# A change to a kernel

A Trainium2 kernel in Tile for eight cores. Each change is traced through the code before it is run; then its result is given, and at the end why.

## The inputs

From the reference program:

~~~python
kernel_name = 'mk_conv_seq_d2_conv_nchw512_r4_beae93'
~~~

The reference program's inputs, by name, type and shape, before any split over the cores:

~~~text
x: bfloat16 [16, 128, 32, 32]
L0_conv_norm_w: bfloat16 [128]
L0_conv_norm_b: bfloat16 [128]
L0_conv_qkv_w: bfloat16 [384, 128]
L0_conv_qkv_b: bfloat16 [384]
L0_conv_proj_w: bfloat16 [128, 128]
L0_conv_proj_b: bfloat16 [128]
L1_conv_norm1_w: bfloat16 [1, 128, 1, 1]
L1_conv_conv_w: bfloat16 [128, 128]
L1_conv_conv_b: bfloat16 [128]
L1_conv_norm2_w: bfloat16 [1, 128, 1, 1]
L1_conv_ffn_w1: bfloat16 [512, 128]
L1_conv_ffn_b1: bfloat16 [512]
L1_conv_ffn_w2: bfloat16 [128, 512]
L1_conv_ffn_b2: bfloat16 [128]
~~~

## The kernel

This version passes the check below.

~~~python
import concourse.bass as bass
import concourse.tile as tile
from concourse import mybir
from concourse.libnrt import (
    PhysicalAddress,
    get_dma_mask_from_physical,
    logical_to_physical_core_id,
)
F32 = mybir.dt.float32
BF16 = mybir.dt.bfloat16
I32 = mybir.dt.int32
ACTF = mybir.ActivationFunctionType
ALU = mybir.AluOpType
ET = mybir.EngineType
C = 128
L = 1024
NIMG = 2
BLOCKS = [(0, 0, 512), (0, 512, 512), (1, 0, 512), (1, 512, 256), (1, 768, 256)]
NB = len(BLOCKS)
LAG = 2
UG = 3
TAIL = [3, 2, 0, 4, 2, 3, 4, 2, 4, 3, 4, 2, 3, 1, 4, 0, 3, 4, 4, 2, 3, 1, 4, 2, 3, 4, 4, 3, 4]
SAFE = 82944.0
def input_shard_spec():
    return {"x": (("core_a", "core_b", "hbm"), None, None, None)}
def kernel(tc, ins, outs):
    nc = tc.nc
    ins = {k: v[tuple(slice(None) for _ in v.shape)] for k, v in ins.items()}
    out = outs[0][:, :, :, :]
    out_v = out.rearrange("(r i) c h w -> i c r (h w)", i=NIMG)
    x_v = ins["x"].rearrange("i c h w -> i c (h w)")
    from contextlib import ExitStack
    with ExitStack() as es:
        cst = es.enter_context(tc.tile_pool(name="cst", bufs=1))
        stg = es.enter_context(tc.tile_pool(name="stg", bufs=1))
        ppool = es.enter_context(tc.tile_pool(name="pp", bufs=6))
        wk = es.enter_context(tc.tile_pool(name="wk", bufs=2))
        wl = es.enter_context(tc.tile_pool(name="wl", bufs=1))
        fb = es.enter_context(tc.tile_pool(name="fb", bufs=2))
        ps_s = es.enter_context(
            tc.tile_pool(name="ps_s", bufs=2, space=bass.MemoryType.PSUM)
        )
        ps_m = es.enter_context(
            tc.tile_pool(name="ps_m", bufs=2, space=bass.MemoryType.PSUM)
        )
        def misc(shape=(C, 512), dt=F32):
            return ps_m.tile(list(shape), dt, name="misc", tag="m")
        def stile():
            return ps_s.tile([C, UG * 512], F32, name="sps", tag="s")
        recv = [stg.tile([C, 8, w], BF16, name=f"recv{b}") for b, (_, _, w) in enumerate(BLOCKS)]
        ysb = [stg.tile([C, w], BF16, name=f"ysb{b}") for b, (_, _, w) in enumerate(BLOCKS)]
        cc = es.enter_context(
            tc.collective(
                replica_groups=[list(range(8))],
                shared_outs=[r[:] for r in recv],
                sems=NB,
            )
        )
        ms = tc.manual_schedule(engines={ET.PE, ET.Activation, ET.DVE, ET.Pool})
        es.enter_context(ms)
        xs = [cst.tile([C, L], BF16, name=f"x{i}") for i in range(NIMG)]
        nc.sync.dma_start(out=xs[0][:, 0:512], in_=x_v[0, :, 0:512])
        nc.scalar.dma_start(out=xs[0][:, 512:1024], in_=x_v[0, :, 512:1024])
        qw_nat = cst.tile([C, 3, C], BF16, name="qw_nat")
        nc.sync.dma_start(
            out=qw_nat[:], in_=ins["L0_conv_qkv_w"].rearrange("(t p) c -> p t c", p=C)
        )
        NV = 7
        vecs = cst.tile([NV, C], BF16, name="vecs")
        vec_srcs = [
            ins["L0_conv_norm_w"],
            ins["L0_conv_norm_b"],
            ins["L0_conv_proj_b"],
            ins["L1_conv_conv_b"],
            ins["L1_conv_ffn_b2"],
            ins["L1_conv_norm1_w"].rearrange("a c h w -> (a c h w)"),
            ins["L1_conv_norm2_w"].rearrange("a c h w -> (a c h w)"),
        ]
        qb_row = cst.tile([1, 3 * C], BF16, name="qb_row")
        b1_row = cst.tile([1, 4 * C], BF16, name="b1_row")
        nc.scalar.dma_start(out=vecs[0:1, :], in_=vec_srcs[0][None, :])
        nc.sync.dma_start(out=vecs[1:2, :], in_=vec_srcs[1][None, :])
        nc.scalar.dma_start(out=qb_row[:], in_=ins["L0_conv_qkv_b"][None, :])
        nc.scalar.preload_act_table_set("exp_and_others")
        nc.sync.dma_start(out=xs[1][:], in_=x_v[1])
        for i in range(2, 7):
            nc.sync.dma_start(out=vecs[i : i + 1, :], in_=vec_srcs[i][None, :])
        nc.sync.dma_start(out=b1_row[:], in_=ins["L1_conv_ffn_b1"][None, :])
        pw_nat = cst.tile([C, C], BF16, name="pw_nat")
        nc.sync.dma_start(out=pw_nat[:], in_=ins["L0_conv_proj_w"])
        cw_nat = cst.tile([C, C], BF16, name="cw_nat")
        nc.sync.dma_start(out=cw_nat[:], in_=ins["L1_conv_conv_w"])
        w1_nat = cst.tile([C, 4, C], BF16, name="w1_nat")
        nc.sync.dma_start(
            out=w1_nat[:], in_=ins["L1_conv_ffn_w1"].rearrange("(t p) c -> p t c", p=C)
        )
        w2_nat = cst.tile([C, 4 * C], BF16, name="w2_nat")
        nc.sync.dma_start(out=w2_nat[:], in_=ins["L1_conv_ffn_w2"])
        ident = cst.tile([C, C], BF16, name="ident")
        identf = cst.tile([C, C], F32, name="identf")
        nc.gpsimd.memset(identf[:], 0.0)
        nc.gpsimd.affine_select(
            out=identf[:], in_=identf[:], compare_op=ALU.not_equal, fill=1.0, base=0,
            pattern=[[-1, C]], channel_multiplier=1,
        )
        neg_half = cst.tile([C, 8], F32, name="neg_half")
        nc.gpsimd.memset(neg_half[:], -0.5)
        vT = [cst.tile([C, 8, 8, 32], BF16, name=f"vT{i}") for i in range(NIMG)]
        pw_pad = cst.tile([C, 8, 32], BF16, name="pw_pad")
        mneg = cst.tile([C, 8, 8, 32], BF16, name="mneg")
        nc.gpsimd.memset(vT[0][:, :, :, 16:32], 1.0)
        nc.gpsimd.memset(pw_pad[:], 0.0)
        ones_b = cst.tile([C, C], BF16, name="ones_b")
        nc.vector.memset(ones_b[:], 1.0)
        ones_r = cst.tile([1, 512], BF16, name="ones_r")
        nc.vector.memset(ones_r[:], 1.0)
        mean_col = cst.tile([C, 1], BF16, name="mean_col")
        nc.vector.memset(mean_col[:], 1.0 / C)
        wqT = cst.tile([C, 8, 32], BF16, name="wqT")
        wkT = cst.tile([C, 8, 32], BF16, name="wkT")
        wvT = cst.tile([C, 8, 16], BF16, name="wvT")
        nc.vector.memset(wqT[:], 0.0)
        nc.vector.memset(wkT[:], 0.0)
        brow = cst.tile([1, 3, 8, 32], BF16, name="brow")
        nc.vector.memset(brow[:], 0.0)
        nc.vector.memset(brow[:, 1, :, 16:17], 1.0)
        nc.vector.tensor_copy(ident[:], identf[:])
        gsum = cst.tile([C, 32], F32, name="gsum")
        nc.vector.tensor_reduce(
            out=gsum[:], in_=identf[:].rearrange("p (g k) -> p g k", k=4),
            axis=mybir.AxisListType.X, op=ALU.add,
        )
        gmat = cst.tile([C, 32, 4], F32, name="gmat")
        nc.vector.tensor_scalar(
            out=gmat[:], in0=gsum[:, :, None].to_broadcast([C, 32, 4]),
            scalar1=0.25, scalar2=None, op0=ALU.mult,
        )
        hid = [cst.tile([C, L], BF16, name=f"hid{i}") for i in range(NIMG)]
        qT = [[cst.tile([C, L], BF16, name=f"q{i}{g}") for g in range(2)] for i in range(NIMG)]
        kT = [[cst.tile([C, L], BF16, name=f"k{i}{g}") for g in range(2)] for i in range(NIMG)]
        vcol = cst.tile([C, NV], F32, name="vcol")
        bcol = cst.tile([C, 6], F32, name="bcol")
        bvb = cst.tile([C, 2], BF16, name="bvb")
        pbias = cst.tile([C, 1], F32, name="pbias")
        pwT = cst.tile([C, 2, C], BF16, name="pwT")
        cwT = cst.tile([C, C], BF16, name="cwT")
        w1T = cst.tile([C, 4 * C], BF16, name="w1T")
        w2T = cst.tile([C, 4, C], BF16, name="w2T")
        dsel = cst.tile([C, 4], F32, name="dsel")
        hsel = cst.tile([C, 4], BF16, name="hsel")
        hselh = cst.tile([C, 4], F32, name="hselh")
        NW, NBB, PB, CB, B2, N1W, N2W = range(7)
        gnt = {}
        def gn_stats(i, h):
            if h == 0:
                gnt[i] = cst.tile([C, 2, 6], F32, name=f"bnst{i}")
            nc.vector.bn_stats(
                out=gnt[i][:, h, :], in_=xs[i][:, 512 * h : 512 * h + 512]
            )
        def gn_mm(i):
            st = gnt[i]
            mv = wk.tile([C, 2], F32, name="mv", tag="mv")
            nc.vector.bn_aggr(out=mv[:], in_=st[:].rearrange("p a b -> p (a b)"))
            st2 = wk.tile([C, 2], F32, name="st2", tag="st2")
            nc.vector.tensor_copy(st2[:, 0:1], mv[:, 0:1])
            nc.vector.scalar_tensor_tensor(
                out=st2[:, 1:2], in0=mv[:, 0:1], scalar=mv[:, 0:1], in1=mv[:, 1:2],
                op0=ALU.mult, op1=ALU.add,
            )
            gps = misc((C, 2))
            nc.tensor.matmul(
                gps[:], lhsT=gmat[:].rearrange("p g k -> p (g k)"), rhs=st2[:],
                start=True, stop=True,
            )
            gm = wk.tile([C, 4], F32, name="gm", tag="gm")
            nc.vector.tensor_copy(gm[:, 0:2], gps[:])
            nc.vector.scalar_tensor_tensor(
                out=gm[:, 2:3], in0=gm[:, 0:1], scalar=gm[:, 0:1], in1=gm[:, 1:2],
                op0=ALU.mult, op1=ALU.subtract,
            )
            nc.vector.tensor_scalar(
                out=gm[:, 2:3], in0=gm[:, 2:3], scalar1=-1.0, scalar2=1e-5,
                op0=ALU.mult, op1=ALU.add,
            )
            rs = wk.tile([C, 3], F32, name="rs", tag="rs")
            nc.gpsimd.tensor_tensor(
                out=rs[:, 0:1], in0=gm[:, 2:3], in1=neg_half[:, 0:1], op=ALU.pow
            )
            gnt[i] = (gm, rs)
        def gn_scale(i):
            gm, rs = gnt[i]
            nc.vector.tensor_tensor(
                out=rs[:, 1:2], in0=rs[:, 0:1], in1=vcol[:, NW : NW + 1], op=ALU.mult
            )
            nc.vector.scalar_tensor_tensor(
                out=rs[:, 2:3], in0=gm[:, 0:1], scalar=rs[:, 1:2],
                in1=vcol[:, NBB : NBB + 1], op0=ALU.mult, op1=ALU.subtract,
            )
            for h in range(2):
                nc.vector.tensor_scalar(
                    out=hid[i][:, 512 * h : 512 * h + 512],
                    in0=xs[i][:, 512 * h : 512 * h + 512],
                    scalar1=rs[:, 1:2], scalar2=rs[:, 2:3],
                    op0=ALU.mult, op1=ALU.subtract,
                )
        def qk_mm(dst_ps, i, s, g, c0, n):
            w = (wqT, wkT)[s]
            nc.tensor.matmul(
                dst_ps,
                lhsT=w[:, 4 * g : 4 * g + 4, :].rearrange("c h k -> c (h k)"),
                rhs=hid[i][:, c0 : c0 + n],
                start=True, stop=True,
            )
        def qk_evac(src_ps, i, s, g, c0, n, act=False):
            dst = (qT, kT)[s][i][g][:, c0 : c0 + n]
            bias = bcol[:, 2 * s + g : 2 * s + g + 1]
            if act:
                nc.scalar.activation(out=dst, in_=src_ps, func=ACTF.Identity, bias=bias)
            else:
                nc.vector.tensor_scalar(
                    out=dst, in0=src_ps, scalar1=bias, scalar2=None, op0=ALU.add,
                )
        gn_stats(0, 0)
        gn_stats(0, 1)
        gn_mm(0)
        tp = misc((C, 3, C), BF16)
        for t in range(3):
            nc.tensor.transpose(tp[:, t, :], qw_nat[:, t, :], ident[:])
        tpv = tp[:].rearrange("c t (a) -> c (t a)").rearrange("c (h k) -> c h k", k=48)
        sa = stile()
        vps = sa[:, 0:16].bitcast(BF16)
        nc.tensor.transpose(vps[:, 0:2], vecs[0:2, :], ident[0:2, 0:2])
        nc.vector.tensor_copy(vcol[:, 0:2], vps[:, 0:2])
        qbv = qb_row[:].rearrange("p (h k) -> p h k", k=48)
        for s in range(3):
            nc.vector.tensor_copy(brow[:, s, :, 0:16], qbv[:, :, 16 * s : 16 * s + 16])
        nc.vector.tensor_copy(wqT[:, :, 0:16], tpv[:, :, 0:16])
        nc.vector.tensor_copy(wkT[:, :, 0:16], tpv[:, :, 16:32])
        for s in range(3):
            for g in range(2):
                nc.tensor.matmul(
                    sa[:, 512 + 2 * s + g : 512 + 2 * s + g + 1],
                    lhsT=brow[:, s, 4 * g : 4 * g + 4, :].rearrange("p h k -> p (h k)"),
                    rhs=ones_b[0:1, 0:1],
                    start=True, stop=True,
                )
        gn_scale(0)
        nc.vector.tensor_copy(bcol[:], sa[:, 512:518])
        sb = stile()
        qk_mm(sb[:, 0:512], 0, 0, 0, 0, 512)
        qk_mm(sb[:, 512:1024], 0, 1, 0, 0, 512)
        qk_evac(sb[:, 0:256], 0, 0, 0, 0, 256, act=True)
        qk_evac(sb[:, 256:512], 0, 0, 0, 256, 256)
        qk_evac(sb[:, 512:768], 0, 1, 0, 0, 256, act=True)
        qk_evac(sb[:, 768:1024], 0, 1, 0, 256, 256)
        nc.vector.tensor_copy(wvT[:], tpv[:, :, 32:48])
        def f_qk(i, s, g, h):
            ps = misc()
            qk_mm(ps[:], i, s, g, 512 * h, 512)
            qk_evac(ps[:], i, s, g, 512 * h, 512)
        def f_v(i, half):
            ps = misc()
            for t in range(4):
                nc.tensor.matmul(
                    ps[:, 128 * t : 128 * t + 128],
                    lhsT=hid[i][:, 128 * (4 * half + t) : 128 * (4 * half + t) + 128],
                    rhs=wvT[:].rearrange("c h k -> c (h k)"),
                    start=True, stop=True,
                )
            nc.vector.tensor_copy(
                vT[i][:, 4 * half : 4 * half + 4, :, 0:16],
                ps[:].rearrange("p (s h k) -> p s h k", s=4, h=8),
            )
        flag = [cst.tile([1, 1], I32, name=f"flag{i}") for i in range(NIMG)]
        sqt = {}
        def f_square(i, s, g):
            src = (qT, kT)[s][i][g]
            t = wk.tile([C, L], BF16, name="sq", tag=f"sq{s}{g}", bufs=1)
            nc.vector.tensor_tensor(out=t[:], in0=src[:], in1=src[:], op=ALU.mult)
            sqt[(i, s, g)] = t
        def f_norms(i):
            ps = misc((C, 2, 2, 8, 4))
            for s in range(2):
                for g in range(2):
                    for t in range(8):
                        nc.tensor.matmul(
                            ps[:, s, g, t, :],
                            lhsT=sqt[(i, s, g)][:, 128 * t : 128 * t + 128],
                            rhs=hsel[:], start=True, stop=True,
                        )
            mx = wk.tile([C, 2], F32, name="nmx", tag="nmx")
            nc.vector.tensor_reduce(
                out=mx[:], in_=ps[:].rearrange("p s g t k -> p s (g t k)"),
                axis=mybir.AxisListType.X, op=ALU.max,
            )
            return mx
        def f_flag(i, mx):
            ps = misc((1, 2, C))
            for s in range(2):
                nc.tensor.matmul(
                    ps[:, s, :], lhsT=mx[:, s : s + 1], rhs=identf[:],
                    start=True, stop=True,
                )
            m2 = wk.tile([1, 4], F32, name="m2", tag="m2")
            nc.vector.tensor_reduce(
                out=m2[:, 0:2], in_=ps[:], axis=mybir.AxisListType.X, op=ALU.max,
            )
            nc.vector.tensor_tensor(
                out=m2[:, 2:3], in0=m2[:, 0:1], in1=m2[:, 1:2], op=ALU.mult
            )
            nc.vector.tensor_scalar(
                out=flag[i][:], in0=m2[:, 2:3], scalar1=SAFE, scalar2=None, op0=ALU.is_le,
            )
        def gen_pro0():
            f_v(0, 0)
            yield 1
            f_qk(0, 1, 0, 1)
            yield 1
            f_v(0, 1)
            yield 1
            f_qk(0, 0, 1, 0)
            yield 1
            f_qk(0, 1, 1, 0)
            nc.vector.tensor_reduce(
                out=hselh[:], in_=identf[:].rearrange("p (j k) -> p j k", k=32),
                axis=mybir.AxisListType.X, op=ALU.add,
            )
            nc.vector.tensor_copy(
                dsel[:], identf[:].rearrange("p (j k) -> p j k", k=32)[:, :, 16]
            )
            yield 1
            f_qk(0, 1, 1, 1)
            f_square(0, 1, 0)
            yield 1
            f_qk(0, 0, 0, 1)
            f_square(0, 1, 1)
            yield 1
            f_qk(0, 0, 1, 1)
            f_square(0, 0, 0)
            f_square(0, 0, 1)
            nc.vector.tensor_copy(hsel[:], hselh[:])
            yield 2
            mx = f_norms(0)
            yield 1
            f_flag(0, mx)
            yield 1
        def gen_w():
            vp = misc((C, 16), BF16)
            nc.tensor.transpose(vp[:, 0:NV], vecs[0:NV, :], ident[0:NV, 0:NV])
            nc.vector.tensor_copy(vcol[:, 2:NV], vp[:, 2:NV])
            nc.vector.tensor_copy(
                pw_pad[:, :, 0:16], pw_nat[:].rearrange("o (h k) -> o h k", k=16)
            )
            yield 1
            pp = misc((C, 2, C), BF16)
            for g in range(2):
                nc.tensor.transpose(
                    pp[:, g, :],
                    pw_pad[:, 4 * g : 4 * g + 4, :].rearrange("o h k -> o (h k)"),
                    ident[:],
                )
            nc.vector.tensor_copy(pwT[:], pp[:])
            nc.vector.tensor_copy(bvb[:], bcol[:, 4:6])
            yield 2
            pb = misc((C, 1))
            for g in range(2):
                nc.tensor.matmul(
                    pb[:], lhsT=pwT[:, g, :], rhs=bvb[:, g : g + 1],
                    start=(g == 0), stop=(g == 1),
                )
            nc.vector.tensor_tensor(
                out=pbias[:], in0=pb[:], in1=vcol[:, PB : PB + 1], op=ALU.add
            )
            yield 1
            cp = misc((C, C), BF16)
            nc.tensor.transpose(cp[:], cw_nat[:], ident[:])
            nc.vector.tensor_copy(cwT[:], cp[:])
            yield 1
            wp = misc((C, 4, C), BF16)
            for t in range(4):
                nc.tensor.transpose(wp[:, t, :], w1_nat[:, t, :], ident[:])
            nc.vector.tensor_scalar(
                out=w1T[:], in0=wp[:].rearrange("c t h -> c (t h)"),
                scalar1=vcol[:, N2W : N2W + 1], scalar2=None, op0=ALU.mult,
            )
            yield 1
            wp2 = misc((C, 4, C), BF16)
            for t in range(4):
                nc.tensor.transpose(wp2[:, t, :], w2_nat[:, C * t : C * t + C], ident[:])
            nc.vector.tensor_copy(w2T[:], wp2[:])
            yield 1
        def gen_img1():
            nc.gpsimd.memset(vT[1][:, :, :, 16:32], 1.0)
            nc.gpsimd.memset(mneg[:], 0.0)
            gn_stats(1, 0)
            gn_stats(1, 1)
            yield 1
            gn_mm(1)
            yield 2
            gn_scale(1)
            yield 2
            for g in range(2):
                for s in range(2):
                    for h in range(2):
                        f_qk(1, s, g, h)
                        yield 1
                    f_square(1, s, g)
                f_v(1, g)
                yield 1
            yield 1
            mx = f_norms(1)
            yield 2
            f_flag(1, mx)
            yield 1
        def put_max(i):
            mxs = fb.tile([C, 8, 8], F32, name="mxs", tag="mxs", bufs=1)
            for g in range(2):
                for j in range(4):
                    rows = slice(32 * j, 32 * j + 32)
                    for tt in range(8):
                        sp = stile()
                        for h in range(2):
                            nc.tensor.matmul(
                                sp[:, 512 * h : 512 * h + 512],
                                lhsT=qT[i][g][rows, 128 * tt : 128 * tt + 128],
                                rhs=kT[i][g][rows, 512 * h : 512 * h + 512],
                                start=True, stop=True,
                            )
                        hd = 4 * g + j
                        nc.vector.tensor_reduce(
                            out=mxs[:, tt, hd : hd + 1], in_=sp[:, 0:1024],
                            axis=mybir.AxisListType.X, op=ALU.max,
                        )
            nc.vector.tensor_scalar(
                out=mneg[:, :, :, 16], in0=mxs[:], scalar1=-1.0, scalar2=None,
                op0=ALU.mult,
            )
            for g in range(2):
                sp = stile()
                for tt in range(8):
                    nc.tensor.matmul(
                        sp[:, 128 * tt : 128 * tt + 128],
                        lhsT=mneg[:, tt, 4 * g : 4 * g + 4, :].rearrange("p h k -> p (h k)"),
                        rhs=ident[:], start=True, stop=True,
                    )
                nc.vector.tensor_tensor(
                    out=qT[i][g][:], in0=sp[:, 0:1024], in1=qT[i][g][:], op=ALU.add
                )
        an_t = {}
        def gen_norm(b, g, pv):
            w = BLOCKS[b][2]
            nt = w // C
            pvs = wk.tile([C, 512], F32, name="pvs", tag="pvs")
            nc.vector.tensor_copy(pvs[:, 0:w], pv[:, 0:w])
            yield 1
            dps = misc((C, 4, 4))
            for t in range(nt):
                nc.tensor.matmul(
                    dps[:, t, :], lhsT=pvs[:, C * t : C * t + C], rhs=dsel[:],
                    start=True, stop=True,
                )
            rt = wk.tile([C, 4, 4], F32, name="rt", tag="rt")
            nc.vector.reciprocal(rt[:, 0:nt], dps[:, 0:nt])
            rx = wk.tile([C, 4, 4, 32], F32, name="rx", tag="rx")
            nc.gpsimd.tensor_copy(
                rx[:, 0:nt], rt[:, 0:nt, :, None].to_broadcast([C, nt, 4, 32])
            )
            yield 2
            rb = misc()
            for t in range(nt):
                nc.tensor.matmul(
                    rb[:, C * t : C * t + C],
                    lhsT=rx[:, t].rearrange("p j k -> p (j k)"),
                    rhs=identf[:], start=True, stop=True,
                )
            an = wk.tile([C, 512], BF16, name=f"an{g}", tag=f"an{g}")
            nc.vector.tensor_tensor(
                out=an[:, 0:w], in0=pvs[:, 0:w], in1=rb[:, 0:w], op=ALU.mult
            )
            an_t[(b, g)] = an
            yield 2
        def rms(b, src, nm, wcol=None):
            w = BLOCKS[b][2]
            nt = w // C
            sq = wk.tile([C, 512], BF16, name="rsq", tag="rsq")
            nc.vector.tensor_tensor(out=sq[:, 0:w], in0=src[:], in1=src[:], op=ALU.mult)
            yield 2
            mp = misc((C, 4))
            for t in range(nt):
                nc.tensor.matmul(
                    mp[:, t : t + 1], lhsT=sq[:, C * t : C * t + C], rhs=mean_col[:],
                    start=True, stop=True,
                )
            me = wk.tile([C, 4], F32, name="me", tag="me")
            nc.vector.tensor_scalar(
                out=me[:, 0:nt], in0=mp[:, 0:nt], scalar1=1e-8, scalar2=None, op0=ALU.add
            )
            rr = wk.tile([C, 4], BF16, name="rr", tag="rr")
            nc.gpsimd.tensor_tensor(
                out=rr[:, 0:nt], in0=me[:, 0:nt], in1=neg_half[:, 0:nt], op=ALU.pow
            )
            yield 3
            rb = misc()
            for t in range(nt):
                nc.tensor.matmul(
                    rb[:, C * t : C * t + C],
                    lhsT=rr[:, t : t + 1].to_broadcast([C, C]),
                    rhs=ident[:], start=True, stop=True,
                )
            xn = wl.tile([C, w], BF16, name=f"xn{nm}{b}")
            if wcol is None:
                nc.vector.tensor_tensor(out=xn[:], in0=src[:], in1=rb[:, 0:w], op=ALU.mult)
            else:
                nc.vector.scalar_tensor_tensor(
                    out=xn[:], in0=src[:], scalar=wcol, in1=rb[:, 0:w],
                    op0=ALU.mult, op1=ALU.mult,
                )
            rms_out[(b, nm)] = xn
        rms_out = {}
        def gen_l1(b):
            i, t0, w = BLOCKS[b]
            pp = misc()
            for g in range(2):
                nc.tensor.matmul(
                    pp[:, 0:w], lhsT=pwT[:, g, :], rhs=an_t[(b, g)][:, 0:w],
                    start=(g == 0), stop=(g == 1),
                )
            x1 = wl.tile([C, w], F32, name=f"x1{b}")
            nc.vector.scalar_tensor_tensor(
                out=x1[:], in0=pp[:, 0:w], scalar=pbias[:], in1=xs[i][:, t0 : t0 + w],
                op0=ALU.add, op1=ALU.add,
            )
            yield from rms(b, x1, "a", vcol[:, N1W : N1W + 1])
            yield "gate"
            h1 = wl.tile([C, w], BF16, name=f"h1{b}")
            nc.scalar.activation(out=h1[:], in_=rms_out[(b, "a")][:], func=ACTF.Gelu)
            yield 1
            cp = misc()
            nc.tensor.matmul(cp[:, 0:w], lhsT=cwT[:], rhs=h1[:], start=True, stop=True)
            x2 = wl.tile([C, w], F32, name=f"x2{b}")
            nc.vector.scalar_tensor_tensor(
                out=x2[:], in0=cp[:, 0:w], scalar=vcol[:, CB : CB + 1], in1=x1[:],
                op0=ALU.add, op1=ALU.add,
            )
            yield from rms(b, x2, "b")
            yield "gate"
            xn2 = rms_out[(b, "b")]
            h2 = wl.tile([C, 4, w], BF16, name=f"h2{b}")
            per = UG * 512 // w
            for t0_ in range(0, 4, per):
                n = min(per, 4 - t0_)
                fp = stile()
                for t in range(n):
                    o = fp[:, w * t : w * t + w]
                    nc.tensor.matmul(
                        o, lhsT=b1_row[:, C * (t0_ + t) : C * (t0_ + t) + C],
                        rhs=ones_r[:, 0:w], start=True, stop=False,
                    )
                    nc.tensor.matmul(
                        o, lhsT=w1T[:, C * (t0_ + t) : C * (t0_ + t) + C], rhs=xn2[:],
                        start=False, stop=True,
                    )
                nc.scalar.activation(
                    out=h2[:, t0_ : t0_ + n, :].rearrange("p t w -> p (t w)"),
                    in_=fp[:, 0 : n * w], func=ACTF.Gelu,
                )
            yield 2
            yp = misc()
            for t in range(4):
                nc.tensor.matmul(
                    yp[:, 0:w], lhsT=w2T[:, t, :], rhs=h2[:, t, :],
                    start=(t == 0), stop=(t == 3),
                )
            nc.vector.scalar_tensor_tensor(
                out=ysb[b][:], in0=yp[:, 0:w], scalar=vcol[:, B2 : B2 + 1], in1=x2[:],
                op0=ALU.add, op1=ALU.add,
            )
            send(b)
        def send(b):
            i, t0, w = BLOCKS[b]
            cols = slice(t0, t0 + w)
            for arm in tc.SwitchCoreId([ET.Pool, ET.SP]):
                rank = arm.logical % 8
                base = arm.logical - rank
                phys = [
                    logical_to_physical_core_id(base + r, arm.node_id_4)
                    for r in range(8)
                ]
                me = arm.pa.phys
                if rank == 0:
                    cc.wait_entry_barrier(synchronizes=[recv[b][:]])
                    nc.sync.dma_start(out=out_v[i, :, 0, cols], in_=ysb[b][:])
                    total = sum(
                        get_dma_mask_from_physical(phys[r], me).bit_count()
                        for r in range(1, 8)
                    )
                    cc.wait_inc(cc.sems[b], total, acquire=[recv[b][:]])
                    nc.sync.dma_start(
                        out=out_v[i, :, 1:8, cols], in_=recv[b][:, 1:8, :]
                    )
                else:
                    pa = PhysicalAddress.from_phys(phys[0], node_id=arm.node_id_4)
                    cc.remote_dma(
                        recv[b][:, rank, :], ysb[b][:],
                        remote_sem=cc.sems[b], pid=pa.pnc, routing_id=pa.rid,
                        dma_engine_mask=get_dma_mask_from_physical(me, phys[0]),
                    )
        def warm_up(sp, cols):
            nc.tensor.matmul(
                sp[:, 0:cols], lhsT=ones_b[:], rhs=kT[0][0][:, 0:cols],
                start=True, stop=True,
            )
        units = [
            (b, g, sg, j)
            for b in range(NB) for g in range(2)
            for sg in range(8 * BLOCKS[b][2] // 512) for j in range(4)
        ]
        groups = [units[n : n + UG] for n in range(0, len(units), UG)]
        NS = len(groups)
        ptiles = {}
        pvt = {}
        last_step = {}
        for n, grp in enumerate(groups):
            for u in grp:
                last_step[u[0]] = n
        def emit_s(n, pt=None, warm=0):
            sp = stile()
            if warm:
                warm_up(sp, warm)
            for u, (b, g, sg, j) in enumerate(groups[n]):
                i, t0, w = BLOCKS[b]
                for k in range(512 // w):
                    st = sg * (512 // w) + k
                    nc.tensor.matmul(
                        sp[:, 512 * u + w * k : 512 * u + w * k + w],
                        lhsT=kT[i][g][32 * j : 32 * j + 32, 128 * st : 128 * st + 128],
                        rhs=qT[i][g][32 * j : 32 * j + 32, t0 : t0 + w],
                        start=True, stop=True,
                    )
            if pt is None:
                pt = ppool.tile([C, UG * 512], BF16, name="pt", tag="pt")
            w = 512 * len(groups[n])
            nc.scalar.activation(
                out=pt[:, 0:w], in_=sp[:, 0:w], func=ACTF.Exp, scale=0.25
            )
            return pt
        def emit_pv(n, pt):
            for u, (b, g, sg, j) in enumerate(groups[n]):
                i, t0, w = BLOCKS[b]
                if (b, g) not in pvt:
                    pvt[(b, g)] = misc()
                pv = pvt[(b, g)]
                for k in range(512 // w):
                    st = sg * (512 // w) + k
                    nc.tensor.matmul(
                        pv[32 * j : 32 * j + 32, 0:w],
                        lhsT=vT[i][:, st, 4 * g + j, :],
                        rhs=pt[:, 512 * u + w * k : 512 * u + w * k + w],
                        start=(st == 0), stop=(st == 7),
                        skip_group_check=True,
                    )
                    if (st, j) == (7, 3):
                        post.append((b, g, pv))
        post = []
        fill = {}
        gated = {}
        def add(name, gen, n, prio):
            fill[name] = [gen, n, prio]
        def run(name, n):
            f = fill[name]
            r = next(f[0], "end")
            if r == "end":
                del fill[name]
            elif r == "gate":
                gated[name] = fill.pop(name)
            else:
                f[1] = n + r
            return r
        def open_gate(name, n):
            f = gated.pop(name)
            f[1] = n
            f[2] = 30 + name
            fill[name] = f
        def chain(b, g, pv):
            yield from gen_norm(b, g, pv)
            if g == 1:
                yield from gen_l1(b)
        def do_post(n):
            while post:
                b, g, pv = post.pop(0)
                name = b if g == 1 else (b, 0)
                add(name, chain(b, g, pv), n, -1)
                run(name, n)
                if g == 1:
                    fill[name][2] = b
        def fillers(n, k):
            for _ in range(k):
                ready = [(f[2], f[1], nm) for nm, f in fill.items() if f[1] <= n]
                if not ready:
                    return
                nm = min(ready, key=lambda r: r[0:2])[2]
                run(nm, n)
        G0 = 11
        G1 = 39
        MID = 62
        add("pro0", gen_pro0(), 0, -2)
        for n in range(NS):
            ptiles[n] = emit_s(n, warm=512 if n > 2 else 0)
            if n >= LAG:
                emit_pv(n - LAG, ptiles.pop(n - LAG))
            nb = len(post)
            do_post(n)
            if not nb:
                fillers(n, 1 if n else 2)
            if n == 4:
                add("w", gen_w(), n, 20)
            if n == 12:
                add("i1", gen_img1(), n, -0.5)
            if n == G0:
                safe = nc.values_load(
                    flag[0][:], engines=[ET.PE, ET.DVE, ET.Activation],
                    min_val=0, max_val=1,
                    skip_runtime_bounds_check_because="result of a comparison",
                )
                with tc.If(safe == 0, preferred_fallthrough_block=False):
                    put_max(0)
                    for r in range(G0 + 1):
                        if r in ptiles:
                            emit_s(r, ptiles[r])
                        else:
                            pt = fb.tile([C, UG * 512], BF16, name="rpt", tag="rpt")
                            emit_s(r, pt)
                            emit_pv(r, pt)
            if n == G1:
                assert "i1" not in fill
                safe = nc.values_load(
                    flag[1][:], engines=[ET.PE, ET.DVE],
                    min_val=0, max_val=1,
                    skip_runtime_bounds_check_because="result of a comparison",
                )
                with tc.If(safe == 0, preferred_fallthrough_block=False):
                    put_max(1)
            if n == MID:
                for nm in sorted(gated):
                    open_gate(nm, n)
                    run(nm, n)
        for n in range(NS - LAG, NS):
            emit_pv(n, ptiles.pop(n))
        do_post(NS)
        for nm in [z for z in fill if isinstance(z, tuple)]:
            while nm in fill:
                run(nm, NS)
        for b in TAIL:
            if b in gated:
                open_gate(b, NS)
            run(b, NS)
        assert not fill and not gated, (list(fill), list(gated))
~~~

## The check

Each version is built for the chip and then run in the instruction-level simulator with its race detector on. The run must end, and the outputs must be finite and agree with the reference within bounds. A version can fail by a data race, a semaphore race, a deadlock, NaN or inf, wrong values, a read of memory that it has not written, or a refusal by the build. The simulator fills memory that was never written with NaN and refuses most reads of bytes that still belong to an earlier tile. Tile gives a tile its slot at its first write; tiles of one tag take their slots in the order in which the code first writes them, while other ready work may be reordered; a deadlock over slots is found when the kernel is built.

## Change 1, to the kernel above

~~~diff
--- before.py
+++ after.py
@@ -20,6 +20,7 @@
 LAG = 2
 UG = 3
 TAIL = [3, 2, 0, 4, 2, 3, 4, 2, 4, 3, 4, 2, 3, 1, 4, 0, 3, 4, 4, 2, 3, 1, 4, 2, 3, 4, 4, 3, 4]
+WARM = (4, 12)
 SAFE = 82944.0
 def input_shard_spec():
     return {"x": (("core_a", "core_b", "hbm"), None, None, None)}
@@ -107,11 +108,14 @@
         nc.gpsimd.memset(neg_half[:], -0.5)
         vT = [cst.tile([C, 8, 8, 32], BF16, name=f"vT{i}") for i in range(NIMG)]
         pw_pad = cst.tile([C, 8, 32], BF16, name="pw_pad")
-        mneg = cst.tile([C, 8, 8, 32], BF16, name="mneg")
+        mneg = cst.tile([C, 4, 4, 32], BF16, name="mneg")
         nc.gpsimd.memset(vT[0][:, :, :, 16:32], 1.0)
+        nc.gpsimd.memset(mneg[:], 0.0)
         nc.gpsimd.memset(pw_pad[:], 0.0)
         ones_b = cst.tile([C, C], BF16, name="ones_b")
         nc.vector.memset(ones_b[:], 1.0)
+        junk = cst.tile([C, 512], BF16, name="junk")
+        nc.vector.memset(junk[:], 0.0)
         ones_r = cst.tile([1, 512], BF16, name="ones_r")
         nc.vector.memset(ones_r[:], 1.0)
         mean_col = cst.tile([C, 1], BF16, name="mean_col")
@@ -146,7 +150,7 @@
         cwT = cst.tile([C, C], BF16, name="cwT")
         w1T = cst.tile([C, 4 * C], BF16, name="w1T")
         w2T = cst.tile([C, 4, C], BF16, name="w2T")
-        dsel = cst.tile([C, 4], F32, name="dsel")
+        dsel = cst.tile([C, 4], BF16, name="dsel")
         hsel = cst.tile([C, 4], BF16, name="hsel")
         hselh = cst.tile([C, 4], F32, name="hselh")
         NW, NBB, PB, CB, B2, N1W, N2W = range(7)
@@ -167,6 +171,9 @@
                 out=st2[:, 1:2], in0=mv[:, 0:1], scalar=mv[:, 0:1], in1=mv[:, 1:2],
                 op0=ALU.mult, op1=ALU.add,
             )
+            gnt[i] = st2
+        def gn_mm2(i):
+            st2 = gnt[i]
             gps = misc((C, 2))
             nc.tensor.matmul(
                 gps[:], lhsT=gmat[:].rearrange("p g k -> p (g k)"), rhs=st2[:],
@@ -220,9 +227,20 @@
                 nc.vector.tensor_scalar(
                     out=dst, in0=src_ps, scalar1=bias, scalar2=None, op0=ALU.add,
                 )
+        def warm_up(sp, cols):
+            nc.tensor.matmul(
+                sp[:, 0:cols], lhsT=ones_b[:], rhs=junk[:, 0:cols],
+                start=True, stop=True,
+            )
+        wt = stile()
+        for r in range(10):
+            warm_up(wt, 256)
         gn_stats(0, 0)
         gn_stats(0, 1)
         gn_mm(0)
+        gn_mm2(0)
+        for r in range(WARM[0]):
+            warm_up(wt, 128)
         tp = misc((C, 3, C), BF16)
         for t in range(3):
             nc.tensor.transpose(tp[:, t, :], qw_nat[:, t, :], ident[:])
@@ -244,6 +262,8 @@
                     rhs=ones_b[0:1, 0:1],
                     start=True, stop=True,
                 )
+        for r in range(WARM[1]):
+            warm_up(wt, 128)
         gn_scale(0)
         nc.vector.tensor_copy(bcol[:], sa[:, 512:518])
         sb = stile()
@@ -254,6 +274,14 @@
         qk_evac(sb[:, 512:768], 0, 1, 0, 0, 256, act=True)
         qk_evac(sb[:, 768:1024], 0, 1, 0, 256, 256)
         nc.vector.tensor_copy(wvT[:], tpv[:, :, 32:48])
+        nc.vector.tensor_reduce(
+            out=hselh[:], in_=identf[:].rearrange("p (j k) -> p j k", k=32),
+            axis=mybir.AxisListType.X, op=ALU.add,
+        )
+        nc.vector.tensor_copy(hsel[:], hselh[:])
+        nc.vector.tensor_copy(
+            dsel[:], identf[:].rearrange("p (j k) -> p j k", k=32)[:, :, 16]
+        )
         def f_qk(i, s, g, h):
             ps = misc()
             qk_mm(ps[:], i, s, g, 512 * h, 512)
@@ -271,34 +299,45 @@
                 vT[i][:, 4 * half : 4 * half + 4, :, 0:16],
                 ps[:].rearrange("p (s h k) -> p s h k", s=4, h=8),
             )
-        flag = [cst.tile([1, 1], I32, name=f"flag{i}") for i in range(NIMG)]
+        flag = [cst.tile([1, 1], I32, name=f"flag{i}") for i in range(NIMG + 1)]
+        nmx = [cst.tile([C, 2, 2, 2], F32, name=f"nmx{i}") for i in range(NIMG)]
         sqt = {}
-        def f_square(i, s, g):
+        def f_square(i, s, g, h):
+            if (i, s, g) not in sqt:
+                sqt[(i, s, g)] = wk.tile([C, L], BF16, name="sq", tag=f"sq{s}{g}", bufs=1)
+            cols = slice(512 * h, 512 * h + 512)
             src = (qT, kT)[s][i][g]
-            t = wk.tile([C, L], BF16, name="sq", tag=f"sq{s}{g}", bufs=1)
-            nc.vector.tensor_tensor(out=t[:], in0=src[:], in1=src[:], op=ALU.mult)
-            sqt[(i, s, g)] = t
-        def f_norms(i):
-            ps = misc((C, 2, 2, 8, 4))
-            for s in range(2):
-                for g in range(2):
-                    for t in range(8):
-                        nc.tensor.matmul(
-                            ps[:, s, g, t, :],
-                            lhsT=sqt[(i, s, g)][:, 128 * t : 128 * t + 128],
-                            rhs=hsel[:], start=True, stop=True,
-                        )
-            mx = wk.tile([C, 2], F32, name="nmx", tag="nmx")
-            nc.vector.tensor_reduce(
-                out=mx[:], in_=ps[:].rearrange("p s g t k -> p s (g t k)"),
-                axis=mybir.AxisListType.X, op=ALU.max,
-            )
-            return mx
-        def f_flag(i, mx):
+            nc.vector.tensor_tensor(
+                out=sqt[(i, s, g)][:, cols], in0=src[:, cols], in1=src[:, cols],
+                op=ALU.mult,
+            )
+        def f_norm(i, parts):
+            ps = misc((C, len(parts), 4, 4))
+            for n_, (s, g, h) in enumerate(parts):
+                for t in range(4):
+                    c0 = 512 * h + 128 * t
+                    nc.tensor.matmul(
+                        ps[:, n_, t, :], lhsT=sqt[(i, s, g)][:, c0 : c0 + 128],
+                        rhs=hsel[:], start=True, stop=True,
+                    )
+            for n_, (s, g, h) in enumerate(parts):
+                nc.vector.tensor_reduce(
+                    out=nmx[i][:, s, g, h : h + 1],
+                    in_=ps[:, n_].rearrange("p t k -> p (t k)"),
+                    axis=mybir.AxisListType.X, op=ALU.max,
+                )
+        def f_flag1(parts):
+            mc = wk.tile([C, 2], BF16, name="mc", tag="mc")
+            for s, ap in enumerate(parts):
+                nc.vector.tensor_reduce(
+                    out=mc[:, s : s + 1], in_=ap, axis=mybir.AxisListType.X, op=ALU.max
+                )
+            return mc
+        def f_flag2(fl, mc):
             ps = misc((1, 2, C))
             for s in range(2):
                 nc.tensor.matmul(
-                    ps[:, s, :], lhsT=mx[:, s : s + 1], rhs=identf[:],
+                    ps[:, s, :], lhsT=mc[:, s : s + 1], rhs=ident[:],
                     start=True, stop=True,
                 )
             m2 = wk.tile([1, 4], F32, name="m2", tag="m2")
@@ -309,41 +348,45 @@
                 out=m2[:, 2:3], in0=m2[:, 0:1], in1=m2[:, 1:2], op=ALU.mult
             )
             nc.vector.tensor_scalar(
-                out=flag[i][:], in0=m2[:, 2:3], scalar1=SAFE, scalar2=None, op0=ALU.is_le,
-            )
+                out=fl[:], in0=m2[:, 2:3], scalar1=SAFE, scalar2=None, op0=ALU.is_le,
+            )
+        def all_norms(i):
+            return [nmx[i][:, s].rearrange("p g h -> p (g h)") for s in range(2)]
         def gen_pro0():
             f_v(0, 0)
-            yield 1
+            yield 0
             f_qk(0, 1, 0, 1)
+            f_square(0, 0, 0, 0)
+            f_square(0, 1, 0, 0)
+            f_square(0, 1, 0, 1)
+            yield 1
+            f_qk(0, 0, 1, 0)
+            yield 1
+            f_qk(0, 1, 1, 0)
+            yield 1
+            f_norm(0, [(0, 0, 0), (1, 0, 0), (1, 0, 1)])
+            mc = f_flag1([nmx[0][:, 0, 0, 0:1], nmx[0][:, 1, 0, :]])
+            yield 1
+            f_qk(0, 1, 1, 1)
+            f_flag2(flag[2], mc)
             yield 1
             f_v(0, 1)
-            yield 1
-            f_qk(0, 0, 1, 0)
-            yield 1
-            f_qk(0, 1, 1, 0)
-            nc.vector.tensor_reduce(
-                out=hselh[:], in_=identf[:].rearrange("p (j k) -> p j k", k=32),
-                axis=mybir.AxisListType.X, op=ALU.add,
-            )
-            nc.vector.tensor_copy(
-                dsel[:], identf[:].rearrange("p (j k) -> p j k", k=32)[:, :, 16]
-            )
-            yield 1
-            f_qk(0, 1, 1, 1)
-            f_square(0, 1, 0)
+            f_square(0, 1, 1, 0)
+            f_square(0, 1, 1, 1)
             yield 1
             f_qk(0, 0, 0, 1)
-            f_square(0, 1, 1)
-            yield 1
+            yield 0
             f_qk(0, 0, 1, 1)
-            f_square(0, 0, 0)
-            f_square(0, 0, 1)
-            nc.vector.tensor_copy(hsel[:], hselh[:])
-            yield 2
-            mx = f_norms(0)
-            yield 1
-            f_flag(0, mx)
-            yield 1
+            yield 1
+            f_norm(0, [(1, 1, 0), (1, 1, 1)])
+            f_square(0, 0, 0, 1)
+            f_square(0, 0, 1, 0)
+            f_square(0, 0, 1, 1)
+            yield 1
+            f_norm(0, [(0, 0, 1), (0, 1, 0), (0, 1, 1)])
+            mc = f_flag1(all_norms(0))
+            yield 1
+            f_flag2(flag[0], mc)
         def gen_w():
             vp = misc((C, 16), BF16)
             nc.tensor.transpose(vp[:, 0:NV], vecs[0:NV, :], ident[0:NV, 0:NV])
@@ -391,11 +434,12 @@
             yield 1
         def gen_img1():
             nc.gpsimd.memset(vT[1][:, :, :, 16:32], 1.0)
-            nc.gpsimd.memset(mneg[:], 0.0)
             gn_stats(1, 0)
             gn_stats(1, 1)
             yield 1
             gn_mm(1)
+            yield 1
+            gn_mm2(1)
             yield 2
             gn_scale(1)
             yield 2
@@ -404,53 +448,59 @@
                     for h in range(2):
                         f_qk(1, s, g, h)
                         yield 1
-                    f_square(1, s, g)
+                        f_square(1, s, g, h)
                 f_v(1, g)
+                yield 2
+                f_norm(1, [(0, g, 0), (0, g, 1)])
                 yield 1
-            yield 1
-            mx = f_norms(1)
-            yield 2
-            f_flag(1, mx)
-            yield 1
-        def put_max(i):
-            mxs = fb.tile([C, 8, 8], F32, name="mxs", tag="mxs", bufs=1)
-            for g in range(2):
+                f_norm(1, [(1, g, 0), (1, g, 1)])
+                yield 1
+            mc = f_flag1(all_norms(1))
+            yield 1
+            f_flag2(flag[1], mc)
+        def put_max(i, parts):
+            for g, hf in parts:
+                mxs = fb.tile([C, 4, 4], F32, name="mxs", tag="mxs")
                 for j in range(4):
                     rows = slice(32 * j, 32 * j + 32)
-                    for tt in range(8):
+                    for tt in range(4):
+                        t0 = 512 * hf + 128 * tt
                         sp = stile()
                         for h in range(2):
                             nc.tensor.matmul(
                                 sp[:, 512 * h : 512 * h + 512],
-                                lhsT=qT[i][g][rows, 128 * tt : 128 * tt + 128],
+                                lhsT=qT[i][g][rows, t0 : t0 + 128],
                                 rhs=kT[i][g][rows, 512 * h : 512 * h + 512],
                                 start=True, stop=True,
                             )
-                        hd = 4 * g + j
                         nc.vector.tensor_reduce(
-                            out=mxs[:, tt, hd : hd + 1], in_=sp[:, 0:1024],
+                            out=mxs[:, tt, j : j + 1], in_=sp[:, 0:1024],
                             axis=mybir.AxisListType.X, op=ALU.max,
                         )
-            nc.vector.tensor_scalar(
-                out=mneg[:, :, :, 16], in0=mxs[:], scalar1=-1.0, scalar2=None,
-                op0=ALU.mult,
-            )
-            for g in range(2):
+                nc.vector.tensor_scalar(
+                    out=mneg[:, :, :, 16], in0=mxs[:], scalar1=-1.0, scalar2=None,
+                    op0=ALU.mult,
+                )
                 sp = stile()
-                for tt in range(8):
+                for tt in range(4):
                     nc.tensor.matmul(
                         sp[:, 128 * tt : 128 * tt + 128],
-                        lhsT=mneg[:, tt, 4 * g : 4 * g + 4, :].rearrange("p h k -> p (h k)"),
+                        lhsT=mneg[:, tt].rearrange("p h k -> p (h k)"),
                         rhs=ident[:], start=True, stop=True,
                     )
-                nc.vector.tensor_tensor(
-                    out=qT[i][g][:], in0=sp[:, 0:1024], in1=qT[i][g][:], op=ALU.add
-                )
+                qs = qT[i][g][:, 512 * hf : 512 * hf + 512]
+                nc.vector.tensor_tensor(out=qs, in0=sp[:, 0:512], in1=qs, op=ALU.add)
+        def unless_safe(fl, engines):
+            safe = nc.values_load(
+                fl[:], engines=engines, min_val=0, max_val=1,
+                skip_runtime_bounds_check_because="result of a comparison",
+            )
+            return tc.If(safe == 0, preferred_fallthrough_block=False)
         an_t = {}
         def gen_norm(b, g, pv):
             w = BLOCKS[b][2]
             nt = w // C
-            pvs = wk.tile([C, 512], F32, name="pvs", tag="pvs")
+            pvs = wk.tile([C, 512], BF16, name="pvs", tag="pvs")
             nc.vector.tensor_copy(pvs[:, 0:w], pv[:, 0:w])
             yield 1
             dps = misc((C, 4, 4))
@@ -461,7 +511,7 @@
                 )
             rt = wk.tile([C, 4, 4], F32, name="rt", tag="rt")
             nc.vector.reciprocal(rt[:, 0:nt], dps[:, 0:nt])
-            rx = wk.tile([C, 4, 4, 32], F32, name="rx", tag="rx")
+            rx = wk.tile([C, 4, 4, 32], BF16, name="rx", tag="rx")
             nc.gpsimd.tensor_copy(
                 rx[:, 0:nt], rt[:, 0:nt, :, None].to_broadcast([C, nt, 4, 32])
             )
@@ -471,7 +521,7 @@
                 nc.tensor.matmul(
                     rb[:, C * t : C * t + C],
                     lhsT=rx[:, t].rearrange("p j k -> p (j k)"),
-                    rhs=identf[:], start=True, stop=True,
+                    rhs=ident[:], start=True, stop=True,
                 )
             an = wk.tile([C, 512], BF16, name=f"an{g}", tag=f"an{g}")
             nc.vector.tensor_tensor(
@@ -605,11 +655,6 @@
                         remote_sem=cc.sems[b], pid=pa.pnc, routing_id=pa.rid,
                         dma_engine_mask=get_dma_mask_from_physical(me, phys[0]),
                     )
-        def warm_up(sp, cols):
-            nc.tensor.matmul(
-                sp[:, 0:cols], lhsT=ones_b[:], rhs=kT[0][0][:, 0:cols],
-                start=True, stop=True,
-            )
         units = [
             (b, g, sg, j)
             for b in range(NB) for g in range(2)
@@ -669,6 +714,7 @@
         def run(name, n):
             f = fill[name]
             r = next(f[0], "end")
+            print('LOG', n, name, r)
             if r == "end":
                 del fill[name]
             elif r == "gate":
@@ -692,7 +738,7 @@
                 add(name, chain(b, g, pv), n, -1)
                 run(name, n)
                 if g == 1:
-                    fill[name][2] = b
+                    fill[name][2] = 5 + b
         def fillers(n, k):
             for _ in range(k):
                 ready = [(f[2], f[1], nm) for nm, f in fill.items() if f[1] <= n]
@@ -700,8 +746,8 @@
                     return
                 nm = min(ready, key=lambda r: r[0:2])[2]
                 run(nm, n)
-        G0 = 11
-        G1 = 39
+        G0 = 5
+        G1 = 40
         MID = 62
         add("pro0", gen_pro0(), 0, -2)
         for n in range(NS):
@@ -711,19 +757,14 @@
             nb = len(post)
             do_post(n)
             if not nb:
-                fillers(n, 1 if n else 2)
-            if n == 4:
-                add("w", gen_w(), n, 20)
-            if n == 12:
+                fillers(n, 2 if n in (0, 6) else 1)
+            if n == 9:
+                add("w", gen_w(), n, 0)
+            if n == 9:
                 add("i1", gen_img1(), n, -0.5)
             if n == G0:
-                safe = nc.values_load(
-                    flag[0][:], engines=[ET.PE, ET.DVE, ET.Activation],
-                    min_val=0, max_val=1,
-                    skip_runtime_bounds_check_because="result of a comparison",
-                )
-                with tc.If(safe == 0, preferred_fallthrough_block=False):
-                    put_max(0)
+                with unless_safe(flag[2], [ET.PE, ET.DVE, ET.Activation]):
+                    put_max(0, [(0, 0)])
                     for r in range(G0 + 1):
                         if r in ptiles:
                             emit_s(r, ptiles[r])
@@ -731,15 +772,17 @@
                             pt = fb.tile([C, UG * 512], BF16, name="rpt", tag="rpt")
                             emit_s(r, pt)
                             emit_pv(r, pt)
+            if n == 9:
+                assert "pro0" not in fill, "pro0"
+                with unless_safe(flag[0], [ET.PE, ET.DVE]):
+                    put_max(0, [(1, 0), (0, 1), (1, 1)])
             if n == G1:
-                assert "i1" not in fill
-                safe = nc.values_load(
-                    flag[1][:], engines=[ET.PE, ET.DVE],
-                    min_val=0, max_val=1,
-                    skip_runtime_bounds_check_because="result of a comparison",
-                )
-                with tc.If(safe == 0, preferred_fallthrough_block=False):
-                    put_max(1)
+                assert "i1" not in fill, "i1"
+                with unless_safe(flag[1], [ET.PE, ET.DVE]):
+                    put_max(1, [(0, 0), (0, 1)])
+            if n == G1 + 5:
+                with unless_safe(flag[1], [ET.PE, ET.DVE]):
+                    put_max(1, [(1, 0), (1, 1)])
             if n == MID:
                 for nm in sorted(gated):
                     open_gate(nm, n)
~~~

### Trace

1. The diff, in order.
- `WARM`: a constant.
- `mneg` shrinks to [C,4,4,32]; its memset moves to the start. `junk` is new, 1 KiB per partition.
- `dsel` becomes BF16.
- `gn_mm` is split; `gnt[i]` carries `st2` between the halves.
- `warm_up` reads `junk`; a new `wt = stile()` (tag s) takes 10+4+12 warm matmuls.
- `hselh`, `hsel`, `dsel` are built in the prologue.
- `flag` has three tiles; `nmx` is a new [C,2,2,2] pair; squares go by half; `f_norm`, `f_flag1`, `f_flag2` are new, with `mc` BF16.
- `gen_pro0` and `gen_img1` are reordered.
- `put_max` goes by (g, half). `pvs` and `rx` become BF16, and `rx` uses `ident`.
- A print; g==1 priority `5 + b`; G0=5, G1=40; `w` and `i1` added at 9; Ifs at 5, 9, 40, 45.

2. Tag s in the prologue. Two slots of three banks. `wt` takes one, `sa` the other. `sb` needs a third allocation: the last `wt` access is the WARM[1] loop, which precedes `sb` in the code. `emit_s(0)` needs `sa` back; its last read is `tensor_copy(bcol[:], sa[:, 512:518])`, also earlier. Total stays at 6+2 = 8 banks. `wt` is never read, and `ones_b` and `junk` are memset before it.

3. Does `gn_mm2` find its operand? `gnt[i] = st2`, then `st2 = gnt[i]`, then `(gm, rs)` is stored before `gn_scale`. Each call pair keeps that order (4th to 6th lines of the prologue; image 1 with yields between).

4. `gen_pro0` by step. n=0 runs two fillers: `f_v(0,0)` (yield 0), then k(g0,h1) and three squares. n=1: q(g1,h0). n=2: k(g1,h0). n=3: `f_norm` over (0,0,0),(1,0,0),(1,0,1), whose squares are from n=0, and `f_flag1`. n=4: k(g1,h1), `flag[2]`. n=5: `f_v(0,1)`, k squares of g1. n=6: two fillers, q(g0,h1) and q(g1,h1). n=7: norm of k g1 and three q squares. n=8: the last norm and `f_flag1`. n=9: `flag[0]`; the generator ends and is deleted, so `assert "pro0" not in fill` holds. All eight `nmx[0]` entries are written by n=8.

5. Consumers. Group 5 is units 15-17 and needs k cols 512:640 of g0 at n=5, written at n=0. g1 starts at unit 32, group 10; q and k are ready by n=4. Vector half 1 is first read by `emit_pv(5)` at n=7, written at n=5. Block 1 begins in group 21.

6. The If at n=5. `ptiles` holds 4 and 5; groups 0-3 were accumulated. The body redoes 0-3 with `start=(st == 0)` on each j's own quadrant, into the existing `pvt[(0,0)]`, and overwrites pt of 4 and 5. `put_max(0,[(0,0)])` needs q g0 cols 0:512 and all k g0, both present. The If at n=9 treats the other three parts; groups up to 9 are units up to 29, all g0 half 0. So no emitted score is stale.

7. `put_max` shapes: `mneg[:, :, :, 16]` is [C,4,4], as is `mxs`; `mneg[:, tt]` flattens to 128 columns. Only column 16 is rewritten; the others stay zero from the early Pool memset.

8. Does `i1` finish by 40? It has 20 steps. Runs: 10, 11, (12 post, 13 chain), 14, (15), 16, (17), 18-21 the four qk, 22 `f_v` (yield 2), 23 post, 24, 25 norms, 26-29, 30 `f_v`, 31 is a gap, 32 norm, 33 post of (1,0), 34 chain, 35 norm, 36 chain, 37 `f_flag1`, 38 chain end, 39 `f_flag2`, end. The assertion at 40 holds with one step to spare. Image 1 scores start with unit 128, group 42; its g1 with unit 160, group 53. Ifs at 40 and 45 are in time.

9. Does `w` write before chain 0 reads? `w` runs at 31, 40, 42, 43, 45, 46, 47: pwT at 40, pbias at 42, w2T at 46. Chain 0 (priority 5) runs its second step at 41, `an` at 48, `gen_l1` at 50. So every weight is written first.

10. Slots of `pvs` (2): (0,1) is taken at 23 and held until 48. (1,0) at 33 takes the one freed at 15, itself freed at 36; (1,1) at 44 needs that one. A strict ring would deadlock here. Slots are not a ring, though: tag m holds a long pv slot while the other is reused many times. The allocation closes. `an0` for block 2 at 58 follows the read of (0,0) at 50.

11. Chains up to MID: chain 0 steps at 50, 52, 57 (gate); chain 1 at 49, 51, 53, 59, 62 (gate, ready at 62 exactly). Both are gated when `n == MID` opens them. From there priorities 7, 8, 9 against 30, 31 choose as 2, 3, 4 did, given both were gated at 62 before too: there chain 1 got its steps at 46-57. So TAIL meets the same state.

12. Is `rr` a deadlock at n=73? Chains 0 and 1 hold both slots from 67 and 69; chain 2 writes a third. Pool waits for chain 0's matmul at 75. The PE work before that needs only `rx` of 72, earlier on Pool. No cycle.

13. Tag m inside fillers: each misc tile is read in its own step, one pv live. At n=4 two are sequential. At group 10 both slots are pv, and `do_post` reads the first before anything else allocates.

14. Operands. BF16 with BF16 in `dps`, `rb`, `f_flag2`. `mc` is a BF16 output of a max reduction; sums still go to F32 (`hselh`), so no low-precision addition is added on the Vector engine. The Trainium skill does not say whether a builder check covers max.

15. Precision. `pvs`, the denominator and the reciprocal each round at BF16, about 0.4% at most, into an `an` already BF16. The flag threshold moves by well under a percent; exp(72) stays finite.

16. Weighing. No unordered access or unwritten read was found. The tightest places are the `i1` assertion, closed by the run at 39, and the gate of chain 1 at 62. The riskiest new access is chain 0's read of `pwT`, closed by `w` having priority 0 and writing at 40. Remaining doubt is rounding and the BF16 max output. The forecast is a pass.

Verdict before the run: it passes the check (chance of passing: 83 in 100).

### Result

The version passed the check.

## Why change 1 passed

A near version read memory that it had not written, or went out of bounds:

~~~text
concourse.bass_interp.WorkerFailure: Worker process crashed during simulation: 1 (exit code 1), 2 (exit code 1), 3 (exit code 1), 4 (exit code 1), 5 (exit code 1), 6 (exit code 1), 7 (exit code 1), 8 (exit code 1)
Worker 1 raised RuntimeError: Attempt to read data for sbuf tensor pwT_211 (id: 57) accessed memory that's uninitialized
(The other workers' errors are in this exception's `raised`, and on stderr.)
~~~

From that version to this one:

~~~diff
--- before.py
+++ after.py
@@ -739,5 +739,5 @@
                 run(name, n)
                 if g == 1:
-                    fill[name][2] = b
+                    fill[name][2] = 5 + b
         def fillers(n, k):
             for _ in range(k):
@@ -760,5 +760,5 @@
                 fillers(n, 2 if n in (0, 6) else 1)
             if n == 9:
-                add("w", gen_w(), n, 20)
+                add("w", gen_w(), n, 0)
             if n == 9:
                 add("i1", gen_img1(), n, -0.5)
~~~

Python order decides this case. The generator steps that write the transposed weights must be traced before block 0's chain reads them in `gen_l1`. The message and the code give this rule.

Block 0's chain starts at n=23. Image 1's filler takes most later turns until n=39.

With `add("w", gen_w(), n, 0)` and `fill[name][2] = 5 + b`, `w` wins every turn it contests against that chain. It runs at 31, 40, 42, 43, 45, 46 and 47. It writes `pwT` at 40, `pbias` at 42, `cwT` at 43 and `w2T` at 46. The chain takes its second step at 41, writes `an` at 48 and first reads `pwT` at 50.

The near version has priority 20 for `w` and `b`, here 0, for the chain. The turn at 31 goes to the chain, and so does the one at 40. `w` gets only its first step, at 41. At 42 the chain enters `gen_l1` and issues `lhsT=pwT[:, g, :]`, before the step that writes `pwT`. The message names that tensor: `pwT_211 ... uninitialized`. These turn numbers come from recounting the code; no log of them is printed.

On a chip. No chip run of this version is shown, and a pass in the simulator leaves that open.

The trace in hindsight. The forecast was right. Step 9 decided it, and its turns recount exactly; step 8's 20 steps, ending at 39, do too. Step 3 is false in "4th to 6th lines of the prologue": counted from `wt = stile()`, `gn_mm(0)` and `gn_mm2(0)` are the 6th and 7th. Its conclusion stands.

Step 10's "Slots are not a ring" rested on inference from tag m, and step 14 left the builder's view of a BF16 max open. The pass settles that the build accepts both, and that step 15's rounding stays within bounds on these inputs. The printed result does not say whether the fallback arms ran, so their values stay open.

To carry over. When priorities or start turns of generator-driven fillers change, replay the scheduler turn by turn and check that each step writing a constant comes before the first step reading it.
